# A change to a kernel

A Trainium2 kernel in raw Bass. Each change is traced through the code before it is run; then its result is given, and at the end why.

## The inputs

From the reference program:

~~~python
kernel_name = 'mk_conv_seq_d2_conv_nchw256_1a2510'
~~~

The reference program's inputs, by name, type and shape:

~~~text
x: float32 [8, 256, 56, 56]
L0_conv_theta_w: float32 [128, 256]
L0_conv_theta_b: float32 [128]
L0_conv_phi_w: float32 [128, 256]
L0_conv_phi_b: float32 [128]
L0_conv_g_w: float32 [128, 256]
L0_conv_g_b: float32 [128]
L0_conv_out_w: float32 [256, 128]
L0_conv_out_b: float32 [256]
L0_conv_bn_gamma: float32 [256]
L0_conv_bn_beta: float32 [256]
L0_conv_bn_mean: float32 [256]
L0_conv_bn_var: float32 [256]
L1_conv_ln_g: float32 [256]
L1_conv_ln_b: float32 [256]
L1_conv_skip_scale: float32 [1]
L1_conv_proj_W: float32 [256, 256]
L1_conv_proj_b: float32 [256]
L1_conv_in_W: float32 [64, 128]
L1_conv_conv_W: float32 [128, 1, 3, 3]
L1_conv_conv_b: float32 [128]
L1_conv_x_proj_W: float32 [4, 36, 128]
L1_conv_dt_W: float32 [4, 128, 4]
L1_conv_dt_b: float32 [4, 128]
L1_conv_A_logs: float32 [512, 16]
L1_conv_Ds: float32 [512]
L1_conv_onorm_g: float32 [128]
L1_conv_onorm_b: float32 [128]
L1_conv_out_W: float32 [128, 64]
~~~

## The kernel

This version passes the check below. Parts that the changes do not touch are left out, as marked.

~~~python
from contextlib import ExitStack
import concourse.bass as bass
from concourse import mybir
F32 = mybir.dt.float32
BF16 = mybir.dt.bfloat16
ALU = mybir.AluOpType
ACT = mybir.ActivationFunctionType
AX = mybir.AxisListType.X
P = 128
B, C, H, W = 8, 256, 56, 56
L = H * W
CH = 8 * W
NC = L // CH
HP, WP = H + 2, W + 2
LP = HP * WP
DI = 128
DM = 64
BR = C // DM
K, N, R = 4, 16, 4
NT = C // P
MT = 112
NM = L // MT
UNITS = B * BR
PAIRS = N // 2
ROUNDS = K * NC
EPS = 1e-5
SMALL = 2.0 ** -8
COLS = ["theta_b", "phi_b", "g_b", "conv_b", "onorm_g", "onorm_b", "skip", "eps", "small"]
COL = {n: i for i, n in enumerate(COLS)}
NCOLS = len(COLS)
for _name, _width in (("out_b", NT), ("gamma", NT), ("beta", NT), ("mean", NT), ("var", NT), ("ln_g", NT),
                      ("ln_b", NT), ("proj_b", NT), ("dt_b", K), ("Ds", K), ("A_logs", K * N)):
    COL[_name] = NCOLS
    NCOLS += _width
TABLES = "natural_log_exp_and_others"
ORDER = [0, 2, 1, 3]
def done(rate, t, i=0):
    return t * rate + (rate + i + 1)
def build(nc, d):
    with ExitStack() as top:
        def sem(name):
            return top.enter_context(nc.semaphore(name))
        def sb(name, shape, dt=F32, scope=top):
            return scope.enter_context(nc.sbuf_tensor(name, shape, dt))
        cols = sb("cols", [P, NCOLS])
        ident = sb("ident", [P, P])
        ones = sb("ones", [P, P])
        ones_di = sb("ones_di", [P, P])
        ones_c = sb("ones_c", [P, P])
        ones3 = sb("ones3", [3, MT], BF16)
        neg_conv_b = sb("neg_conv_b", [P, 1])
        A = sb("A", [P, K * N])
        Ds_sum = sb("Ds_sum", [P, 1])
        dt_shift = sb("dt_shift", [P, K])
        ln_small = sb("ln_small", [P, 2])
        bn_scale = sb("bn_scale", [P, NT])
        bn_shift = sb("bn_shift", [P, NT])
        def col(name, i=0):
            return cols[:, COL[name] + i:COL[name] + i + 1]
        loaded = sem("loaded")
# ... lines 61 to 65 left out
        def passing(eng, name):
            eng.sem_inc(passed[name], 1)
        def rated(name, rate):
            credit[name] = (sem(name), rate)
            return credit[name][0]
# ... lines 71 to 78 left out
        with ExitStack() as s:
# ... lines 80 to 85 left out
            pw = s.enter_context(nc.psum_tensor("pw", [P, K, P], F32))
# ... lines 87 to 127 left out
            h_s = rated("h_s", N)
            c_mm = rated("c_mm", PAIRS)
            p_s = rated("p_s", PAIRS)
            y_mm = rated("y_mm", PAIRS)
            yev = rated("yev", 1)
            bc_mm = rated("bc_mm", 1)
            bc_hi = rated("bc_hi", 1)
            bc_r = rated("bc_r", 1)
            bc_mid = rated("bc_mid", 1)
            bc_lo = rated("bc_lo", 1)
            dt_mm = rated("dt_mm", 1)
            dt_abs = rated("dt_abs", 1)
            dt_relu = rated("dt_relu", 1)
            dt_e = rated("dt_e", 1)
            dt_c = rated("dt_c", 2)
            dt_s = rated("dt_s", 2)
            dt_p = rated("dt_p", 1)
            dt_d = rated("dt_d", 2)
# ... lines 146 to 180 left out
            def _(sp):
                for dst, src in ((cols[:], d["cols"]), (ident[:], d["ident"]), (sel[:], d["sel"]),
                                 (xp[:], d["xp"]), (xdt[:], d["xdt"]), (dtw[:], d["dtw"]),
                                 (inw[:], d["inw2"]), (taps[:], d["taps"]), (w_out[:], d["out_W"]),
                                 (w_proj[:], d["proj_W"].rearrange("(t p) o -> p t o", p=P)),
                                 (w_thph[:], d["thph"].rearrange("(t p) a o -> p t a o", p=P)),
                                 (w_o[:], d["w_o"])):
                    sp.dma_start(dst, src).then_inc(loaded, 16)
            @block.gpsimd
            def _(pool):
                pool.memset(ones[:], 1.0)
                pool.memset(ones_di[:], 1.0 / DI)
                pool.memset(ones_c[:], 1.0 / C)
                pool.memset(ones3[:], 1.0)
                for s_, rate in credit.values():
                    pool.sem_inc(s_, rate)
            @block.tensor
            def _(pe):
                pe.wait_ge(loaded, 16 * 12)
                for k in range(K):
                    mm = pe.matmul(pw[:, k, :], xdt[:, k, :], dtw[:, k, :], start=True, stop=True)
                mm.then_inc(made_pe, 1)
            @block.scalar
            def _(act):
                act.preload_act_table_set(TABLES)
                act.wait_ge(loaded, 16 * 12)
                act.activation(A[:], cols[:, COL["A_logs"]:COL["A_logs"] + K * N], ACT.Exp)\
                   .then_inc(made_act, 1)
                act.activation(tmp[:, 0:NT], cols[:, COL["var"]:COL["var"] + NT], ACT.Ln, bias=col("eps"))\
                   .then_inc(made_act, 1)
                act.activation(ln_small[:, 0:1], col("small"), ACT.Ln, bias=1.0).then_inc(made_act, 1)
                act.wait_ge(made_act, 3)
                act.activation(tmp[:, 2:2 + NT], tmp[:, 0:NT], ACT.Exp, scale=-0.5).then_inc(made_act, 1)
            @block.vector
            def _(dve):
                step = [0]
                def chained(ins):
                    step[0] += 1
                    ins.then_inc(made, 1)
                    dve.wait_ge(made, step[0])
# ... lines 221 to 224 left out
                for j in range(6):
                    dve.tensor_tensor(w_conv[:, j, :], inw[:], taps[:, j, :], ALU.mult)
                dve.tensor_scalar(neg_conv_b[:], col("conv_b"), -1.0, None, ALU.mult)
                chained(dve.tensor_reduce(Ds_sum[:], cols[:, COL["Ds"]:COL["Ds"] + K], AX, ALU.add))
                dve.wait_ge(made_act, 4)
                chained(dve.tensor_scalar(ln_small[:, 1:2], ln_small[:, 0:1], -1.0, None, ALU.mult))
                chained(dve.tensor_scalar(dt_shift[:], cols[:, COL["dt_b"]:COL["dt_b"] + K], ln_small[:, 0:1],
                                          None, ALU.subtract))
                chained(dve.tensor_scalar(A[:], A[:], -1.0, None, ALU.mult))
                g0, b0, m0, o0 = (COL[n] for n in ("gamma", "beta", "mean", "out_b"))
                chained(dve.tensor_tensor(bn_scale[:], cols[:, g0:g0 + NT], tmp[:, 2:2 + NT], ALU.mult))
                chained(dve.tensor_tensor(bn_shift[:], cols[:, o0:o0 + NT], cols[:, m0:m0 + NT], ALU.subtract))
                chained(dve.tensor_tensor(bn_shift[:], bn_shift[:], bn_scale[:], ALU.mult))
                chained(dve.tensor_tensor(bn_shift[:], bn_shift[:], cols[:, b0:b0 + NT], ALU.add))
                dve.wait_ge(made_pe, 1)
                chained(dve.tensor_copy(w_dt[:], pw[:]))
        with ExitStack() as s:
# ... lines 242 to 262 left out
            pp = s.enter_context(nc.psum_tensor("pp", [P, 8, 512], F32))
# ... lines 264 to 285 left out
            def _(pe):
                def scores_t(b, c, m):
                    pe.wait_ge(ex, done(NM, b * NC + c, m - 4))
                    pe.matmul(pp[0:MT, m % 4, 0:CH], ph[:, m * MT:(m + 1) * MT], th[:, bass.ds(c * CH, CH)],
                              start=True, stop=False)
                    pe.matmul(pp[0:MT, m % 4, 0:CH], ones3[:], nrow[:, bass.ds(c * CH, CH)],
                              start=False, stop=True).then_inc(st_mm, 1)
                def weigh(g, m):
                    pe.wait_ge(ex, done(NM, g, m))
                    if m == 0:
                        pe.wait_ge(t0_s, done(1, g - 1))
                    pe.matmul(T, gT[:, m, :], pex[:, m % 4, :], start=(m == 0), stop=(m == NM - 1))\
                      .then_inc(av, 1)
                def chain(g, step):
# ... lines 300 to 311 left out
                    if step == 10:
                        pe.wait_ge(sq_s, done(1, g))
                        pe.matmul(M1, ones_c[:], sq[:, 0, :], start=True, stop=False)
                        pe.matmul(M1, ones_c[:], sq[:, 1, :], start=False, stop=True).then_inc(var_mm, 1)
                def chunk(b, c, chained):
                    g = b * NC + c
                    for m in range(NM + 2):
                        if m < NM:
                            scores_t(b, c, m)
                        if chained:
                            chain(g - 1, m)
                        if m >= 2:
                            weigh(g, m - 2)
# ... lines 325 to 402 left out
                def chunk(b, c, chained):
                    g = b * NC + c
                    for m in range(NM):
                        act.wait_ge(st_mm, done(NM, g, m))
                        act.wait_ge(av, done(NM, g, m - 4))
                        act.wait_ge(acc_s, done(NM, g, m - 4))
                        act.activation(pex[:, m % 4, :], pp[0:MT, m % 4, 0:CH], ACT.Exp, scale=scale)\
                           .then_inc(ex, 1)
                        if chained:
                            chain(g - 1, c - 1, m)
# ... lines 413 to 430 left out
            def _(pool):
                with pool.Fori(0, B * NC) as g:
                    pool.wait_ge(rs_s, done(1, g))
                    pool.wait_ge(xn_s, done(1, g - 1))
                    for t in range(NT):
                        ins = pool.tensor_tensor(xh[:, t, :], xc[:, t, :], rs[:], ALU.mult)
                    ins.then_inc(xh_s, 1)
            @block.vector
            def _(dve):
# ... lines 440 to 457 left out
                def chunk(b, c, chained):
                    g = b * NC + c
                    for m in range(NM):
                        dve.wait_ge(ex, done(NM, g, m))
                        if m == 0:
                            dve.wait_ge(den_mm, done(1, g - 1))
                            dve.tensor_copy(acc[:], pex[:, 0, :]).then_inc(acc_s, 1)
                        else:
                            dve.wait_ge(acc_s, done(NM, g, m - 1))
                            dve.tensor_tensor(acc[:], acc[:], pex[:, m % 4, :], ALU.add).then_inc(acc_s, 1)
                        if chained:
                            chain(g - 1, m)
                with dve.Fori(0, B) as b:
                    with dve.Fori(0, NC) as c:
                        dve.wait_ge(ph_mm, done(1, b * NC + c))
                        dve.tensor_scalar(ph[:, bass.ds(c * CH, CH)], pp[:, 1, 0:CH], col("phi_b"), None,
                                          ALU.add).then_inc(ph_ev, 1)
                    with dve.Fori(0, NC) as c:
                        for j in range(7):
                            dve.wait_ge(s_mm, done(7, b * NC + c, j))
                            bank = 4 * (j % 2)
                            dve.tensor_reduce(mx[:, bass.ds(c, 1), 4 * j:4 * j + 4].rearrange("p a n -> p (a n)"),
                                              pp[0:MT, bank:bank + 4, 0:CH], AX, ALU.max).then_inc(s_max, 1)
                    dve.wait_ge(s_max, done(7, b * NC + (NC - 1), 6))
                    dve.tensor_reduce(mxr[:], mx[:].rearrange("p c n -> p n c"), AX, ALU.max).then_inc(mx_red, 1)
                    dve.wait_ge(mx_t, done(1, b))
                    dve.wait_ge(a_nm, 48 * b)
                    mt = pp[0:NM, 5, 0:MT]
                    dve.tensor_scalar(nh[:, 0, :], mt, -1.0, None, ALU.mult).then_inc(nm_sp, 1)
                    dve.wait_ge(nm_sp, done(5, b, 0))
                    dve.scalar_tensor_tensor(nr[:, 0, :], mt, -1.0, nh[:, 0, :], ALU.mult, ALU.subtract)\
# ... lines 489 to 491 left out
                    dve.wait_ge(nm_sp, done(5, b, 2))
                    dve.tensor_tensor(nr[:, 1, :], nr[:, 0, :], nh[:, 1, :], ALU.subtract).then_inc(nm_sp, 1)
                    dve.wait_ge(nm_sp, done(5, b, 3))
                    dve.tensor_copy(nh[:, 2, :], nr[:, 1, :]).then_inc(nm_sp, 1)
# ... lines 496 to 500 left out
        with ExitStack() as s:
# ... lines 502 to 507 left out
            bc3 = sb("bc3", [P, 2, CH], BF16, scope=s)
            bcr = sb("bcr", [P, CH], scope=s)
# ... lines 510 to 512 left out
            dr = sb("dr", [P, CH], scope=s)
# ... lines 514 to 525 left out
            e_ps = s.enter_context(nc.psum_tensor("e_ps", [P, 2, 512], F32))
            b_ps = s.enter_context(nc.psum_tensor("b_ps", [P, 2, 512], F32))
            c_ps = s.enter_context(nc.psum_tensor("c_ps", [P, 2, 512], F32))
            y_ps = s.enter_context(nc.psum_tensor("y_ps", [P, 512], F32))
            m_ps = s.enter_context(nc.psum_tensor("m_ps", [P, 512], F32))
            Y, M = y_ps[:, 0:CH], m_ps[:, 0:CH]
            block = s.enter_context(nc.Block())
            def natural(q, c):
                return c if q in (0, 1) else NC - 1 - c
            def source(q, c):
                return (xN if q in (0, 2) else xT)[:, bass.ds(natural(q, c) * CH, CH)]
            def sections(eng, body):
                with eng.Fori(0, UNITS) as u:
                    for i, q in enumerate(ORDER):
                        with eng.Fori(0, NC // 2) as c2:
                            for a in (0, 1):
                                c = c2 * 2 + a
                                body(u, u * ROUNDS + c + i * NC, (i * NC + a) % 2, q, c, q, c + 1, i)
                        body(u, u * ROUNDS + (i + 1) * NC - 1, (i * NC + NC - 1) % 2, q, NC - 1,
                             ORDER[(i + 1) % K], 0, i)
            @block.sync
            def _(sp):
                def load_conv(u):
                    src = d["xn"][bass.ds(u * DM, DM)]
                    sp.dma_start(xc_pad[0:DM, :], src).then_inc(c_load, 16)
                    sp.dma_start(xc_pad[DM:P, 0:LP - 1], src[:, 1:LP]).then_inc(c_load, 16)
                def store_tail(u):
                    for c in range(NC):
                        sp.wait_ge(l_bo, done(1, u * NC + c))
                        sp.dma_start(d["bo"][bass.ds(u * DM, DM), c * CH:(c + 1) * CH], bo[:, c % 2, :])\
                          .then_inc(b_store, 16)
# ... lines 557 to 570 left out
            def _(pe):
                def b_pair(t, s, par):
                    pe.wait_ge(b_cp, done(8, t, s - 1))
                    n = 2 * (s % 8)
                    pe.matmul(b_ps[:, 0, 0:CH], sel[:, n, :], bc3[:, par, :], start=True, stop=True)
                    pe.matmul(b_ps[:, 1, 0:CH], sel[:, n + 1, :], bc3[:, par, :], start=True, stop=True)\
                      .then_inc(b_mm, 1)
                def c_pair(t, s, par):
                    pe.wait_ge(p_s, done(8, t, s - 1))
                    n = N + 2 * (s % 8)
                    pe.matmul(c_ps[:, 0, 0:CH], sel[:, n, :], bc3[:, par, :], start=True, stop=True)
                    pe.matmul(c_ps[:, 1, 0:CH], sel[:, n + 1, :], bc3[:, par, :], start=True, stop=True)\
                      .then_inc(c_mm, 1)
                def y_sum(t, s):
                    pe.wait_ge(p_s, done(8, t, s))
                    if s == 0:
                        pe.wait_ge(yev, done(1, t - 1))
                    for i in (0, 1):
                        mm = pe.matmul(Y, ident[:], prod[:, s % 2, i, :], start=(s == 0 and i == 0),
                                       stop=(s == PAIRS - 1 and i == 1))
                    mm.then_inc(y_mm, 1)
                def prep_bc(t, q, c):
                    pe.wait_ge(dt_relu, done(1, t - 1))
                    pe.wait_ge(dt_abs, done(1, t - 1))
                    pe.matmul(M, w_bc[:, q, :], source(q, c), start=True, stop=True).then_inc(bc_mm, 1)
                def prep_dt(t, q, c):
                    pe.wait_ge(bc_hi, done(1, t))
                    pe.wait_ge(bc_r, done(1, t))
                    pe.matmul(M, w_dt[:, q, :], source(q, c), start=True, stop=True).then_inc(dt_mm, 1)
                def m_free(t):
                    if t is not None:
                        pe.wait_ge(dt_relu, done(1, t))
                        pe.wait_ge(dt_abs, done(1, t))
                def conv(v, c, part, t=None):
                    rows = xc_pad[:].rearrange("p (h w) -> p h w", w=WP)
                    for j in part:
                        if j == 0:
                            m_free(t)
                            pe.wait_ge(cv_e, done(1, v - 1))
                        dy, dx = j % 3, 0 if j < 3 else 2
                        mm = pe.matmul(M, w_conv[:, j, :], rows[:, bass.ds(c * 8 + dy, 8), dx:dx + W],
                                       start=(j == 0), stop=(j == 5))
                        if j == 5:
                            mm.then_inc(cv_mm, 1)
                def tail_mean(v, c, t=None):
                    m_free(t)
                    pe.wait_ge(l_yc, done(1, v - 1))
                    pe.matmul(M, ones_di[:], ya[:, bass.ds(c * CH, CH)], start=True, stop=True)\
                      .then_inc(l_mean, 1)
                def tail_var(v, t=None):
                    m_free(t)
                    pe.wait_ge(l_ln, done(1, v - 1))
                    pe.wait_ge(l_sq, done(1, v))
                    pe.matmul(M, ones_di[:], ysq[:], start=True, stop=True).then_inc(l_var, 1)
                def tail_out(v, t=None):
                    m_free(t)
                    pe.wait_ge(l_bo, done(1, v - 1))
                    pe.wait_ge(l_yg, done(1, v))
                    pe.matmul(m_ps[0:DM, 0:CH], w_out[:], yg[:], start=True, stop=True).then_inc(l_out, 1)
                def body(u, t, par, q, c, nq, n_c, sec):
                    last = isinstance(c, int)
                    v, v1 = u * NC, (u + 1) * NC
                    for s in range(1, 9):
                        if s == 7:
                            pe.wait_ge(bc_lo, done(1, t + 1))
                        b_pair(t, s + 1, par if s < 7 else 1 - par)
                        y_sum(t, s - 1)
                        c_pair(t, s, par if s < 8 else 1 - par)
                        if s == 1:
                            if sec == 0:
                                pe.wait_ge(l_yc, done(1, v + c - 1))
                                pe.wait_ge(l_bo, done(1, v - 1))
                                pe.wait_ge(x_s, done(1, v + (NC - 1)))
                            if sec == 1:
                                pe.wait_ge(l_ln, done(1, v + c - 1))
                                pe.wait_ge(l_yc, done(1, v + (NC - 1)))
                                if last:
                                    pe.wait_ge(xt_s, done(1, v + (NC - 2)))
                            if sec == 2:
                                pe.wait_ge(cv_e, done(1, v1 + c - 1))
                                pe.wait_ge(l_ln, done(1, v + (NC - 1)))
                                pe.wait_ge(xt_s, done(1, v + (NC - 1)))
                            if sec == 3:
                                pe.wait_ge(l_bo, done(1, v + c - 1))
                                pe.wait_ge(cv_e, done(1, v1 + (NC - 1)))
                                if last:
                                    pe.wait_ge(x_s, done(1, v1 + (NC - 2)))
                            prep_bc(t + 1, nq, n_c)
                        if s == 2:
                            prep_dt(t + 1, nq, n_c)
                        if s == 5 and sec == 0:
                            tail_mean(v + c, c, t + 1)
                        if s == 5 and sec == 1:
                            tail_var(v + c, t + 1)
                        if s == 5 and sec == 3:
                            tail_out(v + c, t + 1)
                        if s in (5, 6, 7) and sec == 2:
                            conv(v1 + c, c, (2 * (s - 5), 2 * (s - 5) + 1), t + 1)
# ... lines 669 to 673 left out
                pe.wait_ge(x_s, done(1, NC - 1))
                prep_bc(0, ORDER[0], 0)
                prep_dt(0, ORDER[0], 0)
                pe.wait_ge(bc_lo, done(1, 0))
                b_pair(-1, 8, 0)
                b_pair(-1, 9, 0)
                c_pair(-1, 8, 0)
                with pe.Fori(0, UNITS) as u:
                    for i, q in enumerate(ORDER):
                        if i == 2:
                            pe.wait_ge(c_load, 32 * u + 64)
                            passing(pe, "pe")
                        with pe.Fori(0, NC // 2) as c2:
# ... lines 687 to 701 left out
            def _(act):
                act.preload_act_table_set(TABLES)
                def b_copy(t, s):
                    act.wait_ge(b_mm, done(8, t, s))
                    act.wait_ge(dbu_s, done(8, t, s - 4))
                    act.copy(bs[:, s % 4, :, :], b_ps[:, :, 0:CH]).then_inc(b_cp, 1)
                def decay(t, s, q, par):
                    for i in (0, 1):
                        n = 2 * (s % 8) + i
                        act.wait_ge(h_s, done(16, t, 2 * s + i - 2))
                        act.activation(e_ps[:, n % 2, 0:CH], dl[:, par, :], ACT.Exp,
                                       scale=A[:, q * N + n:q * N + n + 1]).then_inc(e_s, 1)
                def prep(t, q, par, s):
                    if s == 1:
                        act.wait_ge(bc_mm, done(1, t))
                        act.wait_ge(c_mm, done(8, t - 2, 7))
                        act.copy(bc3[:, par, :], M).then_inc(bc_hi, 1)
                    if s == 2:
                        act.wait_ge(bc_r, done(1, t))
                        act.copy(bc3[64:P, par, :], bcr[64:P, :]).then_inc(bc_mid, 1)
                    if s == 3:
                        act.wait_ge(dt_mm, done(1, t))
                        act.activation(da[:], M, ACT.Abs, bias=col("dt_b", q)).then_inc(dt_abs, 1)
                        act.wait_ge(dt_abs, done(1, t))
                        act.activation(da[:], da[:], ACT.Exp, scale=-1.0).then_inc(dt_e, 1)
                    if s == 5:
                        act.wait_ge(dt_c, done(2, t, 1))
                        act.activation(da[:], dw[:], ACT.Exp, scale=-0.5).then_inc(dt_s, 1)
                        act.activation(dn[:], dq[:], ACT.Ln, bias=1.0).then_inc(dt_s, 1)
                def conv(v, c):
                    at = bass.ds(c * CH, CH)
                    act.wait_ge(cv_mm, done(1, v))
                    passing(act, "act")
                    act.activation(xN[:, at], M, ACT.Identity, bias=col("conv_b")).then_inc(cv_u, 1)
                    act.activation(sg[:, at], M, ACT.Exp, bias=neg_conv_b[:], scale=-1.0).then_inc(cv_e, 1)
                    act.wait_ge(cv_e, done(1, v))
                    passing(act, "act")
                    act.activation(sg[:, at], sg[:, at], ACT.Ln, bias=1.0).then_inc(cv_l, 1)
                    act.wait_ge(cv_l, done(1, v))
                    passing(act, "act")
                    act.activation(sg[:, at], sg[:, at], ACT.Exp, scale=-1.0).then_inc(cv_s, 1)
                def tail_sq(v, c):
                    act.wait_ge(l_yc, done(1, v))
                    act.wait_ge(l_var, done(1, v - 1))
                    passing(act, "act")
                    act.activation(ysq[:], yc[:, bass.ds(c * CH, CH)], ACT.Square).then_inc(l_sq, 1)
                def tail_rs(v):
                    act.wait_ge(l_var, done(1, v))
                    act.wait_ge(l_yn, done(1, v - 1))
                    act.activation(yrs[:], M, ACT.Ln, bias=col("eps")).then_inc(l_ln, 1)
                    act.wait_ge(l_ln, done(1, v))
                    act.activation(yrs[:], yrs[:], ACT.Exp, scale=-0.5).then_inc(l_rs, 1)
                def tail_affine(v, c):
                    act.wait_ge(l_yn, done(1, v))
                    act.wait_ge(l_out, done(1, v - 1))
                    passing(act, "act")
                    act.activation(yg[:], yc[:, bass.ds(c * CH, CH)], ACT.Identity, bias=col("onorm_b"),
                                   scale=col("onorm_g")).then_inc(l_yg, 1)
                def transpose_x(c):
                    passing(act, "act")
                    act.copy(xT[:, bass.ds(c * CH, CH)].rearrange("p (w h) -> p w h", h=H),
                             xN[:].rearrange("p (h w) -> p w h", w=W)[:, bass.ds(c * 8, 8), :]).then_inc(xt_s, 1)
                def body(u, t, par, q, c, nq, n_c, sec):
                    for s in range(1, 9):
                        if s == 8:
                            act.wait_ge(dt_d, done(2, t + 1, 1))
                        decay(t, s, q if s < 8 else nq, par if s < 8 else 1 - par)
                        b_copy(t, s + 1)
                        if sec == 1 and s == 1:
                            transpose_x(c)
                        prep(t + 1, nq, 1 - par, s)
                        if sec == 1 and s == 2:
                            tail_sq(u * NC + c, c)
                        if sec == 1 and s == 7:
                            tail_rs(u * NC + c)
                        if sec == 2 and s == 8:
                            conv((u + 1) * NC + c, c)
                        if sec == 3 and s == 2:
                            tail_affine(u * NC + c, c)
                with act.Fori(0, NC) as c:
                    conv(c, c)
                for s in (1, 2, 3, 5):
                    prep(0, ORDER[0], 0, s)
                act.wait_ge(dt_d, done(2, 0, 1))
                b_copy(-1, 8)
                decay(-1, 8, ORDER[0], 0)
                b_copy(-1, 9)
                sections(act, body)
                with act.Fori(0, NC) as c:
                    tail_sq(c + UNITS * NC, c)
                    tail_rs(c + UNITS * NC)
                with act.Fori(0, NC) as c:
                    tail_affine(c + UNITS * NC, c)
            @block.gpsimd
            def _(pool):
                def delta_b_u(t, s, par):
                    pool.wait_ge(b_cp, done(8, t, s))
                    pool.wait_ge(h_s, done(16, t, 2 * (s - 4) + 1))
                    pool.tensor_tensor(dbu[:, s % 4, :, :], bs[:, s % 4, :, :],
                                       du[:, par:par + 1, :].to_broadcast([P, 2, CH]), ALU.mult).then_inc(dbu_s, 1)
                def prep(t, q, c, par, s):
                    if s == 6:
                        pool.wait_ge(dt_s, done(2, t, 1))
                        pool.tensor_tensor(dw[:], dw[:], da[:], ALU.mult).then_inc(dt_p, 1)
                        pool.tensor_tensor(dn[:], dn[:], dr[:], ALU.add).then_inc(dt_d, 1)
                        pool.wait_ge(dt_d, done(2, t, 0))
                        pool.wait_ge(e_s, done(16, t - 2, 15))
                        pool.tensor_tensor(dl[:, par, :], dn[:], dw[:], ALU.add).then_inc(dt_d, 1)
                        pool.wait_ge(dt_d, done(2, t, 1))
                        passing(pool, "pool")
                        pool.tensor_tensor(du[:, par, :], dl[:, par, :], source(q, c), ALU.mult).then_inc(dt_u, 1)
                def silu(v, c):
                    at = bass.ds(c * CH, CH)
                    pool.wait_ge(cv_s, done(1, v))
                    passing(pool, "pool")
                    pool.tensor_tensor(xN[:, at], xN[:, at], sg[:, at], ALU.mult).then_inc(x_s, 1)
                def tail_norm(v, c):
                    at = bass.ds(c * CH, CH)
                    pool.wait_ge(l_rs, done(1, v))
                    passing(pool, "pool")
                    pool.tensor_tensor(yc[:, at], yc[:, at], yrs[:], ALU.mult).then_inc(l_yn, 1)
                def body(u, t, par, q, c, nq, n_c, sec):
                    for s in range(1, 9):
                        if s == 7:
                            pool.wait_ge(dt_u, done(1, t + 1))
                        delta_b_u(t, s + 1, par if s < 7 else 1 - par)
                        if sec == 1 and s == 6:
                            pool.wait_ge(xt_s, done(1, u * NC + c))
                        if sec == 3 and s == 6:
                            pool.wait_ge(x_s, done(1, (u + 1) * NC + c))
                        prep(t + 1, nq, n_c, 1 - par, s)
                        if sec == 1 and s == 8:
                            tail_norm(u * NC + c, c)
                        if sec == 3 and s == 2:
                            silu((u + 1) * NC + c, c)
                with pool.Fori(0, NC) as c:
                    silu(c, c)
                pool.wait_ge(x_s, done(1, NC - 1))
                prep(0, ORDER[0], 0, 0, 6)
                pool.wait_ge(dt_u, done(1, 0))
                delta_b_u(-1, 8, 0)
                delta_b_u(-1, 9, 0)
                sections(pool, body)
                with pool.Fori(0, NC) as c:
                    tail_norm(c + UNITS * NC, c)
            @block.vector
            def _(dve):
                def scan(t, s, i, q, first):
                    n = 2 * (s % 8) + i
                    dve.wait_ge(e_s, done(16, t, 2 * s + i))
                    if i == 0:
                        dve.wait_ge(dbu_s, done(8, t, s))
                    a, b, o = e_ps[:, n % 2, 0:CH], dbu[:, s % 4, i, :], h[:, n, :]
                    last = CH - 1
                    if q >= 2:
                        a, b, o, last = a[:, ::-1], b[:, ::-1], o[:, ::-1], 0
                    dve.tensor_tensor_scan(o, a, b, 0.0 if first else h[:, n, last:last + 1],
                                           ALU.mult, ALU.add).then_inc(h_s, 1)
                def product(t, s):
                    dve.wait_ge(c_mm, done(8, t, s))
                    dve.wait_ge(h_s, done(16, t, 2 * s + 1))
                    dve.wait_ge(y_mm, done(8, t, s - 2))
                    n = 2 * (s % 8)
                    dve.tensor_tensor(prod[:, s % 2, :, :], h[:, n:n + 2, :], c_ps[:, :, 0:CH], ALU.mult)\
                       .then_inc(p_s, 1)
                def prep(t, q, par, s):
                    if s == 1:
                        dve.wait_ge(bc_hi, done(1, t))
                        dve.tensor_tensor(bcr[64:P, :], m_ps[64:P, 0:CH], bc3[64:P, par, :], ALU.subtract)\
                           .then_inc(bc_r, 1)
                    if s == 3:
                        dve.wait_ge(bc_mid, done(1, t))
                        dve.tensor_tensor(bc3[96:P, par, :], bcr[96:P, :], bc3[96:P, par, :], ALU.subtract)\
                           .then_inc(bc_lo, 1)
                        dve.wait_ge(dt_abs, done(1, t))
                        dve.tensor_scalar(dr[:], M, dt_shift[:, q:q + 1], ln_small[:, 1:2], ALU.add, ALU.max)\
                           .then_inc(dt_relu, 1)
                    if s == 4:
                        dve.wait_ge(dt_e, done(1, t))
                        dve.tensor_scalar(dq[:], da[:], SMALL, None, ALU.max).then_inc(dt_c, 1)
                        dve.tensor_scalar(dw[:], da[:], SMALL, None, ALU.min).then_inc(dt_c, 1)
                def add_y(t, q, c):
                    dve.wait_ge(y_mm, done(8, t, 7))
                    passing(dve, "dve")
                    p = natural(q, c)
                    if q in (0, 2):
                        to, y = ya[:, bass.ds(p * CH, CH)], Y
                    else:
                        to = ya[:].rearrange("p (h w) -> p w h", w=W)[:, bass.ds(p * 8, 8), :]
                        y = Y.rearrange("p (w h) -> p w h", h=H)
                    if q == 0:
                        ins = dve.scalar_tensor_tensor(to, source(q, c), Ds_sum[:], y, ALU.mult, ALU.add)
                    else:
                        ins = dve.tensor_tensor(to, to, y, ALU.add)
                    ins.then_inc(yev, 1)
                def tail_centre(v, c):
                    at = bass.ds(c * CH, CH)
                    dve.wait_ge(l_mean, done(1, v))
                    dve.tensor_tensor(yc[:, at], ya[:, at], M, ALU.subtract).then_inc(l_yc, 1)
                def add_skip(v, c, slot):
                    dve.wait_ge(l_out, done(1, v))
                    dve.wait_ge(b_store, 16 * v)
                    skip = xs_pad[:].rearrange("p (h w) -> p h w", w=WP)[:, bass.ds(c * 8 + 1, 8), 1:1 + W]
                    dve.scalar_tensor_tensor(bo[:, slot, :].rearrange("p (h w) -> p h w", w=W), skip,
                                             cols[0:DM, COL["skip"]:COL["skip"] + 1],
                                             m_ps[0:DM, 0:CH].rearrange("p (h w) -> p h w", w=W),
                                             ALU.mult, ALU.add).then_inc(l_bo, 1)
                def body(u, t, par, q, c, nq, n_c, sec):
                    last = isinstance(c, int)
                    for s in range(1, 9):
                        sq_, first = (q, False) if s < 8 else (nq, last)
                        scan(t, s, 0, sq_, first)
                        if s < 8:
                            product(t, s - 1)
                        scan(t, s, 1, sq_, first)
                        if s == 7:
                            product(t, 7)
                            if last:
                                edge = CH - 1 if nq < 2 else 0
                                dve.wait_ge(p_s, done(8, t, 7))
                                dve.memset(h[:, 2:N, edge:edge + 1], 0.0).then_inc(h_zero, 1)
                        if s == 8 and last:
                            dve.wait_ge(h_zero, done(K, u, sec))
                        prep(t + 1, nq, 1 - par, s)
                        if sec == 0 and s == 6:
                            tail_centre(u * NC + c, c)
                        if sec == 3 and s == 7:
                            add_skip(u * NC + c, c, (par + 1) % 2)
                    add_y(t, q, c)
                dve.memset(xc_pad[DM:P, LP - 1:LP], 0.0)
                dve.memset(h[:], 0.0)
                dve.memset(ya[:], 0.0).then_inc(zeroed, 1)
                dve.wait_ge(zeroed, 2)
                for s in (1, 3, 4):
                    prep(0, ORDER[0], 0, s)
                scan(-1, 8, 0, ORDER[0], True)
                scan(-1, 8, 1, ORDER[0], True)
                with dve.Fori(0, UNITS) as u:
                    for i, q in enumerate(ORDER):
                        if i == 3:
# ... lines 942 to 954 left out
        with ExitStack() as s:
# ... lines 956 to 961 left out
            fp = s.enter_context(nc.psum_tensor("fp", [P, 8, 512], F32))
# ... lines 963 to 966 left out
            G = 2 * NC
            def turns(eng, first, second):
                first(0, 0, 0, 0, 0)
                with eng.Fori(0, B // 2) as b2:
                    for j in range(G):
                        n = j + 1
                        nb = (b2 * 2 + n // NC) % B if n == G else b2 * 2 + n // NC
                        first(b2 * G + n, n % 2, b2 * NC + n // 2, nb, n % NC)
                        second(b2 * G + j, j % 2, b2 * NC + j // 2, b2 * 2 + j // NC, j % NC)
            @block.sync
            def _(sp):
                def first(g, p, i, b, c):
                    if not isinstance(g, int):
                        sp.wait_ge(f_cen, done(1, g - 2))
                    sp.dma_start(xb[:, p, :, :], d["bo"][bass.ds(b * C + DM, C), c * CH:(c + 1) * CH]
                                 .rearrange("(t p) l -> p t l", p=P)).then_inc(f_load[p], 16)
                def second(g, p, i, b, c):
                    sp.wait_ge(f_oa, done(1, g))
                    sp.wait_ge(f_ov, done(1, g))
                    sp.dma_start(d["out"][bass.ds(b, 1), :, c * CH:(c + 1) * CH]
                                 .rearrange("a (t p) l -> p (a t) l", p=P), f_o[:, p, :, :]).then_inc(f_store[p], 16)
# ... lines 988 to 993 left out
                def first(g, p, i, b, c):
                    pe.wait_ge(f_load[p], 16 * i + 16)
                    for t in range(NT):
                        mm = pe.matmul(mean(p), ones_c[:], xb[:, p, t, :], start=(t == 0), stop=(t == NT - 1))
                    mm.then_inc(f_mean, 1)
                def second(g, p, i, b, c):
                    pe.wait_ge(f_sqr, done(1, g))
                    for t in range(NT):
                        mm = pe.matmul(var(p), ones_c[:], f_sq[:, t, :], start=(t == 0), stop=(t == NT - 1))
                    mm.then_inc(f_var, 1)
                    pe.wait_ge(f_aff, done(1, g))
                    for o in range(NT):
                        for t in range(NT):
                            mm = pe.matmul(res(p, o), w_proj[:, t, o * P:(o + 1) * P], f_xn[:, p, t, :],
                                           start=(t == 0), stop=(t == NT - 1))
                    mm.then_inc(f_mm, 1)
                turns(pe, first, second)
            @block.vector
            def _(dve):
                def first(g, p, i, b, c):
                    dve.wait_ge(f_mean, done(1, g))
                    for t in range(NT):
                        ins = dve.tensor_tensor(f_xc[:, p, t, :], xb[:, p, t, :], mean(p), ALU.subtract)
                    ins.then_inc(f_cen, 1)
                def second(g, p, i, b, c):
                    dve.wait_ge(f_mm, done(1, g))
                    dve.wait_ge(f_store[p], 16 * i)
                    dve.tensor_scalar(f_o[:, p, 1, :], res(p, 1), col("proj_b", 1), None, ALU.add)\
                       .then_inc(f_ov, 1)
                turns(dve, first, second)
            @block.scalar
            def _(act):
                act.preload_act_table_set(TABLES)
                def first(g, p, i, b, c):
                    pass
                def second(g, p, i, b, c):
                    act.wait_ge(f_cen, done(1, g))
                    act.activation(f_sq[:], f_xc[:, p, :, :], ACT.Square).then_inc(f_sqr, 1)
                    act.wait_ge(f_var, done(1, g))
                    act.activation(f_rs[:, p, :], var(p), ACT.Ln, bias=col("eps")).then_inc(f_ln, 1)
                    act.wait_ge(f_ln, done(1, g))
                    act.activation(f_rs[:, p, :], f_rs[:, p, :], ACT.Exp, scale=-0.5).then_inc(f_rsd, 1)
# ... lines 1036 to 1046 left out
            def _(pool):
                with pool.Fori(0, B * NC // 2) as g2:
                    for p in (0, 1):
                        g = g2 * 2 + p
                        pool.wait_ge(f_rsd, done(1, g))
                        pool.wait_ge(f_mm, done(1, g - 2))
                        for t in range(NT):
                            ins = pool.tensor_tensor(f_xn[:, p, t, :], f_xc[:, p, t, :], f_rs[:, p, :], ALU.mult)
                        ins.then_inc(f_nrm, 1)
def kernel(**inputs):
# ... lines 1057 to 1061 left out
    def tiles(v):
        return np.asarray(v, f).reshape(-1, P).T
# ... lines 1064 to 1098 left out
    d = {n[3:]: nc.dram_tensor(n, v.shape, mybir.dt.from_np(v.dtype), kind="ExternalInput").ap()
         for n, v in arrays.items()}
    d["xn"] = nc.dram_tensor("scratch_xn", (B * C, LP), F32, kind="Internal").ap()
    d["bo"] = nc.dram_tensor("scratch_bo", ((UNITS + 1) * DM, L), F32, kind="Internal").ap()
    d["out"] = nc.dram_tensor("out", (B, C, L), F32, kind="ExternalOutput").ap()
# ... lines 1104 to 1107 left out
~~~

## The check

Each version is built for the chip and then run in the instruction-level simulator with its race detector on. The run must end, and the outputs must be finite and agree with the reference within bounds. A version can fail by a data race, a semaphore race, a deadlock, NaN or inf, wrong values, a read of memory that it has not written, or a refusal by the build. The simulator fills memory that was never written with NaN and refuses most reads of bytes that still belong to an earlier tile. The race detector takes semaphore waits and drains, with what follows from them, as order. Queue order serves between TensorE's matmuls and transposes, except in the row-tile case below; on another engine it does not order a compute instruction's write after an earlier compute instruction's read, whatever the distance. It also counts as data races, when nothing orders them, two engines on one PSUM bank and 32-partition quadrant, reads included; two matmuls from different row tiles of one tiling mode into one bank and quadrant; and two Pool instructions in which different Q7 cores both read or both write the same 16 partitions, the cores being counted from each operand's start partition. A wait on an engine's compute instruction covers its earlier compute instructions. Most reads of SBUF or PSUM bytes last written under another tensor's name are refused, padding included.

## Change 1, to the kernel above

~~~diff
--- before.py
+++ after.py
@@ -51,7 +51,6 @@
         neg_conv_b = sb("neg_conv_b", [P, 1])
         A = sb("A", [P, K * N])
         Ds_sum = sb("Ds_sum", [P, 1])
-        dt_shift = sb("dt_shift", [P, K])
         ln_small = sb("ln_small", [P, 2])
         bn_scale = sb("bn_scale", [P, NT])
         bn_shift = sb("bn_shift", [P, NT])
@@ -131,11 +130,13 @@
             y_mm = rated("y_mm", PAIRS)
             yev = rated("yev", 1)
             bc_mm = rated("bc_mm", 1)
+            bc_f = rated("bc_f", 1)
             bc_hi = rated("bc_hi", 1)
             bc_r = rated("bc_r", 1)
             bc_mid = rated("bc_mid", 1)
             bc_lo = rated("bc_lo", 1)
             dt_mm = rated("dt_mm", 1)
+            dt_x = rated("dt_x", 1)
             dt_abs = rated("dt_abs", 1)
             dt_relu = rated("dt_relu", 1)
             dt_e = rated("dt_e", 1)
@@ -228,8 +229,6 @@
                 chained(dve.tensor_reduce(Ds_sum[:], cols[:, COL["Ds"]:COL["Ds"] + K], AX, ALU.add))
                 dve.wait_ge(made_act, 4)
                 chained(dve.tensor_scalar(ln_small[:, 1:2], ln_small[:, 0:1], -1.0, None, ALU.mult))
-                chained(dve.tensor_scalar(dt_shift[:], cols[:, COL["dt_b"]:COL["dt_b"] + K], ln_small[:, 0:1],
-                                          None, ALU.subtract))
                 chained(dve.tensor_scalar(A[:], A[:], -1.0, None, ALU.mult))
                 g0, b0, m0, o0 = (COL[n] for n in ("gamma", "beta", "mean", "out_b"))
                 chained(dve.tensor_tensor(bn_scale[:], cols[:, g0:g0 + NT], tmp[:, 2:2 + NT], ALU.mult))
@@ -590,17 +589,14 @@
                                        stop=(s == PAIRS - 1 and i == 1))
                     mm.then_inc(y_mm, 1)
                 def prep_bc(t, q, c):
-                    pe.wait_ge(dt_relu, done(1, t - 1))
-                    pe.wait_ge(dt_abs, done(1, t - 1))
+                    pe.wait_ge(dt_x, done(1, t - 1))
                     pe.matmul(M, w_bc[:, q, :], source(q, c), start=True, stop=True).then_inc(bc_mm, 1)
                 def prep_dt(t, q, c):
-                    pe.wait_ge(bc_hi, done(1, t))
-                    pe.wait_ge(bc_r, done(1, t))
+                    pe.wait_ge(bc_f, done(1, t))
                     pe.matmul(M, w_dt[:, q, :], source(q, c), start=True, stop=True).then_inc(dt_mm, 1)
                 def m_free(t):
                     if t is not None:
-                        pe.wait_ge(dt_relu, done(1, t))
-                        pe.wait_ge(dt_abs, done(1, t))
+                        pe.wait_ge(dt_x, done(1, t))
                 def conv(v, c, part, t=None):
                     rows = xc_pad[:].rearrange("p (h w) -> p h w", w=WP)
                     for j in part:
@@ -631,11 +627,14 @@
                     last = isinstance(c, int)
                     v, v1 = u * NC, (u + 1) * NC
                     for s in range(1, 9):
-                        if s == 7:
+                        if s == 6:
                             pe.wait_ge(bc_lo, done(1, t + 1))
-                        b_pair(t, s + 1, par if s < 7 else 1 - par)
-                        y_sum(t, s - 1)
+                        if s == 8:
+                            y_sum(t, 7)
+                        b_pair(t, s + 2, par if s < 6 else 1 - par)
                         c_pair(t, s, par if s < 8 else 1 - par)
+                        if s < 8:
+                            y_sum(t, s - 1)
                         if s == 1:
                             if sec == 0:
                                 pe.wait_ge(l_yc, done(1, v + c - 1))
@@ -677,6 +676,7 @@
                 pe.wait_ge(bc_lo, done(1, 0))
                 b_pair(-1, 8, 0)
                 b_pair(-1, 9, 0)
+                b_pair(-1, 10, 0)
                 c_pair(-1, 8, 0)
                 with pe.Fori(0, UNITS) as u:
                     for i, q in enumerate(ORDER):
@@ -712,18 +712,21 @@
                         act.activation(e_ps[:, n % 2, 0:CH], dl[:, par, :], ACT.Exp,
                                        scale=A[:, q * N + n:q * N + n + 1]).then_inc(e_s, 1)
                 def prep(t, q, par, s):
-                    if s == 1:
+                    if s == 2:
                         act.wait_ge(bc_mm, done(1, t))
+                        act.copy(bcr[:], M).then_inc(bc_f, 1)
                         act.wait_ge(c_mm, done(8, t - 2, 7))
-                        act.copy(bc3[:, par, :], M).then_inc(bc_hi, 1)
-                    if s == 2:
-                        act.wait_ge(bc_r, done(1, t))
-                        act.copy(bc3[64:P, par, :], bcr[64:P, :]).then_inc(bc_mid, 1)
+                        act.wait_ge(bc_f, done(1, t))
+                        act.copy(bc3[:, par, :], bcr[:]).then_inc(bc_hi, 1)
                     if s == 3:
                         act.wait_ge(dt_mm, done(1, t))
                         act.activation(da[:], M, ACT.Abs, bias=col("dt_b", q)).then_inc(dt_abs, 1)
+                        act.activation(dr[:], M, ACT.Identity, bias=col("dt_b", q)).then_inc(dt_x, 1)
                         act.wait_ge(dt_abs, done(1, t))
                         act.activation(da[:], da[:], ACT.Exp, scale=-1.0).then_inc(dt_e, 1)
+                    if s == 4:
+                        act.wait_ge(bc_r, done(1, t))
+                        act.copy(bc3[64:P, par, :], bcr[64:P, :]).then_inc(bc_mid, 1)
                     if s == 5:
                         act.wait_ge(dt_c, done(2, t, 1))
                         act.activation(da[:], dw[:], ACT.Exp, scale=-0.5).then_inc(dt_s, 1)
@@ -766,7 +769,7 @@
                         if s == 8:
                             act.wait_ge(dt_d, done(2, t + 1, 1))
                         decay(t, s, q if s < 8 else nq, par if s < 8 else 1 - par)
-                        b_copy(t, s + 1)
+                        b_copy(t, s + 2)
                         if sec == 1 and s == 1:
                             transpose_x(c)
                         prep(t + 1, nq, 1 - par, s)
@@ -780,12 +783,13 @@
                             tail_affine(u * NC + c, c)
                 with act.Fori(0, NC) as c:
                     conv(c, c)
-                for s in (1, 2, 3, 5):
+                for s in (2, 3, 4, 5):
                     prep(0, ORDER[0], 0, s)
                 act.wait_ge(dt_d, done(2, 0, 1))
                 b_copy(-1, 8)
                 decay(-1, 8, ORDER[0], 0)
                 b_copy(-1, 9)
+                b_copy(-1, 10)
                 sections(act, body)
                 with act.Fori(0, NC) as c:
                     tail_sq(c + UNITS * NC, c)
@@ -800,9 +804,10 @@
                     pool.tensor_tensor(dbu[:, s % 4, :, :], bs[:, s % 4, :, :],
                                        du[:, par:par + 1, :].to_broadcast([P, 2, CH]), ALU.mult).then_inc(dbu_s, 1)
                 def prep(t, q, c, par, s):
-                    if s == 6:
+                    if s == 5:
                         pool.wait_ge(dt_s, done(2, t, 1))
                         pool.tensor_tensor(dw[:], dw[:], da[:], ALU.mult).then_inc(dt_p, 1)
+                        pool.wait_ge(dt_relu, done(1, t))
                         pool.tensor_tensor(dn[:], dn[:], dr[:], ALU.add).then_inc(dt_d, 1)
                         pool.wait_ge(dt_d, done(2, t, 0))
                         pool.wait_ge(e_s, done(16, t - 2, 15))
@@ -822,12 +827,12 @@
                     pool.tensor_tensor(yc[:, at], yc[:, at], yrs[:], ALU.mult).then_inc(l_yn, 1)
                 def body(u, t, par, q, c, nq, n_c, sec):
                     for s in range(1, 9):
-                        if s == 7:
+                        if s == 6:
                             pool.wait_ge(dt_u, done(1, t + 1))
-                        delta_b_u(t, s + 1, par if s < 7 else 1 - par)
-                        if sec == 1 and s == 6:
+                        delta_b_u(t, s + 2, par if s < 6 else 1 - par)
+                        if sec == 1 and s == 5:
                             pool.wait_ge(xt_s, done(1, u * NC + c))
-                        if sec == 3 and s == 6:
+                        if sec == 3 and s == 5:
                             pool.wait_ge(x_s, done(1, (u + 1) * NC + c))
                         prep(t + 1, nq, n_c, 1 - par, s)
                         if sec == 1 and s == 8:
@@ -837,10 +842,11 @@
                 with pool.Fori(0, NC) as c:
                     silu(c, c)
                 pool.wait_ge(x_s, done(1, NC - 1))
-                prep(0, ORDER[0], 0, 0, 6)
+                prep(0, ORDER[0], 0, 0, 5)
                 pool.wait_ge(dt_u, done(1, 0))
                 delta_b_u(-1, 8, 0)
                 delta_b_u(-1, 9, 0)
+                delta_b_u(-1, 10, 0)
                 sections(pool, body)
                 with pool.Fori(0, NC) as c:
                     tail_norm(c + UNITS * NC, c)
@@ -865,21 +871,20 @@
                     dve.tensor_tensor(prod[:, s % 2, :, :], h[:, n:n + 2, :], c_ps[:, :, 0:CH], ALU.mult)\
                        .then_inc(p_s, 1)
                 def prep(t, q, par, s):
-                    if s == 1:
+                    if s == 3:
                         dve.wait_ge(bc_hi, done(1, t))
-                        dve.tensor_tensor(bcr[64:P, :], m_ps[64:P, 0:CH], bc3[64:P, par, :], ALU.subtract)\
+                        dve.tensor_tensor(bcr[64:P, :], bcr[64:P, :], bc3[64:P, par, :], ALU.subtract)\
                            .then_inc(bc_r, 1)
-                    if s == 3:
-                        dve.wait_ge(bc_mid, done(1, t))
-                        dve.tensor_tensor(bc3[96:P, par, :], bcr[96:P, :], bc3[96:P, par, :], ALU.subtract)\
-                           .then_inc(bc_lo, 1)
-                        dve.wait_ge(dt_abs, done(1, t))
-                        dve.tensor_scalar(dr[:], M, dt_shift[:, q:q + 1], ln_small[:, 1:2], ALU.add, ALU.max)\
-                           .then_inc(dt_relu, 1)
                     if s == 4:
                         dve.wait_ge(dt_e, done(1, t))
                         dve.tensor_scalar(dq[:], da[:], SMALL, None, ALU.max).then_inc(dt_c, 1)
                         dve.tensor_scalar(dw[:], da[:], SMALL, None, ALU.min).then_inc(dt_c, 1)
+                        dve.tensor_scalar(dr[:], dr[:], ln_small[:, 0:1], ln_small[:, 1:2], ALU.subtract, ALU.max)\
+                           .then_inc(dt_relu, 1)
+                    if s == 5:
+                        dve.wait_ge(bc_mid, done(1, t))
+                        dve.tensor_tensor(bc3[96:P, par, :], bcr[96:P, :], bc3[96:P, par, :], ALU.subtract)\
+                           .then_inc(bc_lo, 1)
                 def add_y(t, q, c):
                     dve.wait_ge(y_mm, done(8, t, 7))
                     passing(dve, "dve")
@@ -932,7 +937,7 @@
                 dve.memset(h[:], 0.0)
                 dve.memset(ya[:], 0.0).then_inc(zeroed, 1)
                 dve.wait_ge(zeroed, 2)
-                for s in (1, 3, 4):
+                for s in (3, 4, 5):
                     prep(0, ORDER[0], 0, s)
                 scan(-1, 8, 0, ORDER[0], True)
                 scan(-1, 8, 1, ORDER[0], True)
~~~

### Trace

1. Hunks in order.
 - `dt_shift` (SBUF) and its DVE setup op go.
 - Semaphores `bc_f`, `dt_x` come, rate 1, credited by Pool through `credit.values()`.
 - PE: `prep_bc` and `m_free` wait on `dt_x`; `prep_dt` waits on `bc_f`.
 - PE body: `b_pair` runs at s+2, `bc_lo` wait at s==6, `y_sum` follows `c_pair` except at s==8; prologue gains `b_pair(-1, 10, 0)`.
 - ACT: M is copied to `bcr[:]`, then `bcr` to `bc3`; Identity copies M to `dr`; `bc_mid` copy at s==4; `b_copy(t, s+2)`.
 - Pool: `delta_b_u(t, s+2)`, prep at s==5, new `dt_relu` wait.
 - DVE: `bc_r` at s==3 from `bcr`; `dt_relu` on `dr` in place at s==4; `bc_lo` at s==5.

2. Counts. `done(rate,t,i) = t*rate + rate + i + 1`; the credit gives t=-1 for free. `b_pair(-1,8)` is index 0 of t=0. Prologue issues indices 0,1,2; body t=0, s=1..8 issues s+2 = 3..10, which is t=0 indices 3..7 and t=1 indices 0..2. For t, s=6 is pair 8, first of t+1, so `par if s < 6 else 1 - par` agrees. `done(8,t,s)` with rate 8 matches `PAIRS`. ACT `b_copy` and Pool `delta_b_u` prologues also have three entries. Counts agree.

3. Is `delta_b_u(t, s+2)` within four `dbu` slots? It waits `h_s, done(16, t, 2*(s-4)+1)`: at body s it needs scan s-2 finished. `b_copy(t,s+2)` waits `dbu_s` at s-2. Slot rings of 4 hold. With `s % 4` and pair s+2, slot reuse is the pair s-2, whose scan is waited. Ordered.

4. Which `du` parity is read? Pair 8 at s==6 reads `du[1-par]`, written by Pool prep at s==5, after `delta_b_u(t,7)`, before s==6 with the `dt_u` wait. The old `du[1-par]` was read by round t-1 pairs on Pool itself. Those reads (last at t-1's s==5, pair 7) must precede the write at t's s==5. `dt_d` waits `e_s, done(16, t-2, 15)` with prep's t: for prep(t+1) that is e_s of t-1's last. The `h_s` wait in `delta_b_u(t,7)` at s=5 covers scan pair 3 of t, whose scan waited `dbu_s` of pair 3 of t, later on Pool than the t-1 reads. That orders the du read before the write.

5. `dl[1-par]` is written at s==5 by Pool and read by decay of t+1 from s==8. Old readers on ACT are decays of t-1 pairs, covered by `e_s done(16,t-1,15)`. ACT waits `dt_d done(2,t+1,1)` at s==8. Ordered.

6. `bc3[1-par]`: written by ACT at s==2 (`bc_hi`), after `c_mm done(8, t-1, 7)` (prep's t is t+1). Readers of that parity on PE: `b_pair` for t-1 and `c_pair` for t-1, last `c_pair(t-1,7)` at t-1's s==7. At s==8 of t-1, `c_pair` uses the other parity. `b_pair` of t-1 is issued earlier on PE. Covered. PE reads the new parity first at s==6 after `bc_lo(t+1)`. `bc_lo` follows `bc_mid`, which follows `bc_r`, which follows `bc_hi`; all covered.

7. `bcr`. ACT writes `bcr[:]` at s==2 of round t. Earlier readers: ACT copies of the previous round (`bc_hi`, `bc_mid`) and DVE `bc_lo` of the previous round at s==5 reading `bcr[96:P]`. What orders the ACT overwrite after DVE's `bc_lo(t)` (previous prep)? Before it ACT waits `bc_mm, done(1,t+1)`; PE issues that matmul in body t at s==1, after the `bc_lo, done(1,t)` wait at t-1's s==6. A wait passed before the matmul issues, so transitively ordered. ACT's own read of `bcr` for `bc_mid` is ordered by `bc_lo` waiting on `bc_mid`. `bc_hi` read precedes it too. DVE's in-place `bcr` write at `bc_r` likewise.
 The in-place subtract at s==3 writes `bcr[64:P]` after `bc_hi`, which is when ACT's copy has finished reading. Ordered.

8. Who else is on M's bank? `bc_f` copy reads M after `bc_mm`; `prep_dt` matmul waits `bc_f`. ACT Abs and Identity read M after `dt_mm`; `dt_x` is the later of the two, and a wait on it covers the earlier. DVE no longer reads M in prep. `prep_bc` in t waits `dt_x(t)` plus section waits for tails: sec 0 `l_yc`, sec 1 `l_ln`, sec 2 `cv_e`, sec 3 `l_bo` of the previous chunk. The conv's `cv_u` read of M precedes `cv_e` on ACT. M is closed.

9. `dr`. ACT writes `dr` at s==3 of round t. Old reader on Pool: `dn + dr` (prep t) in the previous round. What orders that? ACT waited `dt_d, done(2,t,1)` at its s==8 of t-1; the second `dt_d` follows the first on Pool. Ordered. In prologue ACT waits `dt_d done(2,0,1)` too. DVE `dt_relu` writes `dr` in place: it needs `dt_x`. At s==4 DVE waits `dt_e, done(1,t)`; `dt_e` follows `dt_x` in ACT's queue. A wait on an engine's compute instruction covers its earlier compute instructions, so ordered. Pool waits `dt_relu`. `da`: Abs to Exp has its wait.
 `dq`, `dw` writes at s==4: old reads by ACT Ln and Pool's add are before `dt_d(t,1)`, which reaches DVE through `dt_e`. `dn` and `da` likewise through ACT's s==8 wait.

10. Arithmetic: formerly max(M + dt_b - ln, -ln); now `dr` = M + dt_b, then subtract `ln_small[:,0:1]`, max with `ln_small[:,1:2]`. Same values. `ln_small` column pointers are both fp32. `bc3` is bf16 of fp32 `bcr`; the residual steps are the same. Operand partitions 64 and 96 starts match across inputs.

11. PE order: is there a deadlock? At s, PE does b_pair(s+2) [needs b_cp s+1], c_pair(s) [needs p_s s-1], y_sum(s-1) [needs p_s s-1]. `product(t,s-1)` on DVE needs `c_mm` s-1 (issued one step earlier) and `y_mm` s-3. Fine. At s==8: y_sum(7) comes first, then b_pair 10, c_pair 8, needing p_s 7; product(t,7) runs in DVE's s==7, needing c_mm 7 and y_mm 5, which are earlier. At s==7 y_sum(6) follows c_pair 7. Good. b_pair(10) at s==8 waits b_cp 9, from ACT at s==7. Fine.

12. Cross-engine prep cycle. PE s==6 waits `bc_lo(t+1)`, done by DVE at s==5 after scan(t,5) and product(t,4), needing ACT decay 5, `dbu_s` 5 (Pool s=3), c_mm 4. `bc_mid` is at ACT s==4, needing `bc_r` at DVE s==3, needing ACT's s==2. ACT s==4 runs decay 4 and `b_copy` 6, from PE s==4: all before PE s==6. ACT s==5 waits `dt_c` from DVE s==4. Pool s==5 needs `dt_s` at ACT s==5, whose `b_copy(7)` needs PE s==5 and `dbu_s` 3. ACT decay 5 second half needs h_s 9ths, from DVE s==4. DVE s==5 prep waits ACT s==4. No cycle.
 PE s==1/2: `prep_dt` waits `bc_f`, at ACT s==2 after `b_copy(4)` needing PE s==2's b_pair, earlier than prep_dt. ACT s==2's `c_mm done(8,t-1,7)` is past. PE s==3 runs after `bc_f`; ACT s==2 decay needs h_s from DVE scan 1, with c_pair 1 issued. DVE s==3 `bc_hi` from ACT s==2. Closed.
 PE s==5 tail_mean waits `dt_x(t+1)`, ACT s==3, fine; it then waits nothing cyclic.

13. Section extras with moved Pool prep. sec 1 s==5 waits `xt_s(c)`, ACT s==1. sec 3 s==5 waits `x_s`, Pool's own silu at s==2, needing `cv_s` from sec 2. The `source(q, c)` read of xT in prep at sec 1's end: PE's wait and Pool's wait for `xt_s` of u*NC+c, c=6 when last, cover natural order; q=1 then starts xT at sec 2 after all chunks. ORDER's second entry is q=2 (xN), third q=1 (xT, chunk 0 first, read in sec 1's last round): `transpose_x(6)` is in that round at s==1 and waited. Closed.

14. Prologue. ACT preps 2,3,4,5; DVE 3,4,5; Pool 5. PE waits `bc_lo(0)`, reached by ACT s=4 then DVE s=5. ACT s=4 waits `bc_r`, DVE s=3; DVE s=4 waits `dt_e`, ACT s=3; ACT s=5 `dt_c`. Runs. ACT b_copy(-1,10) needs b_pair 10, which waits `b_cp` 9 copied just before; slot wait credits `dbu_s` -1's. Pool `delta_b_u(-1,10)` fine. ACT's decay(-1,8) sits before it and needs only credited h_s. `b_copy` prologue before first `c_pair`: independent.

15. End. In the last body, b_pair 8..10 and prep for t+1 beyond the range now run an extra pair, like pairs 8, 9 before; the dropped lines 669 to 673, 687 to 701 and 942 to 954 hold the PE and DVE edges partly unseen, and nothing printed there counts pairs.

16. Order of `y_sum` against `add_y`: `yev` wait at s==0 only, `y_sum(t,0)` at s==1 after c_pair 1. add_y(t-1) on DVE precedes scan 1 of t; c_pair(1) waits `p_s` 0 from DVE s==1, after add_y(t-1). Good. `prod` slots: product waits `y_mm` s-2. Closed.

17. Weighing: no fault found. The riskiest new access is ACT's full write of `bcr` over DVE's late `bc_lo` read, closed by `pe.wait_ge(bc_lo, done(1, t + 1))` ahead of the next `bc_mm`; next is DVE's in-place `dr`, closed by `dve.wait_ge(dt_e, done(1, t))`. The forecast is a pass, with residual doubt in the unprinted edges.

Verdict before the run: it passes the check (chance of passing: 85 in 100).

### Result

The version passed the check.

## Why change 1 passed

A near version failed with a data race:

~~~text
RaceCondition: Single-core race (core 0)
READ(dr) without proper synchronization with prior op WRITE(dr) which is DVE instruction #2371, but this READ is only synchronized with DVE instructions through #2370.
Prior Instruction I-7397 : DVE TensorScalarPtr out=[dt.float32@dr_set:[[448, 128], [1, 448]]] in=[dt.float32@dr_set:[[448, 128], [1, 448]], dt.float32@ln_small_set:[[2, 128], [1, 1]], dt.float32@ln_small_set+1:[[2, 128], [1, 1]]] op0=AluOpType.subtract reverse0=False op1=AluOpType.max reverse1=False apply_transpose=False is_tensor_scalar_addr=False is_scalar_tensor_tensor=False is_tensor_tensor_scan=False negate_second_output=False  update:S[dt_relu]++1
[cut]
~~~

From that version to this one:

~~~diff
--- before.py
+++ after.py
@@ -808,4 +808,5 @@
                         pool.wait_ge(dt_s, done(2, t, 1))
                         pool.tensor_tensor(dw[:], dw[:], da[:], ALU.mult).then_inc(dt_p, 1)
+                        pool.wait_ge(dt_relu, done(1, t))
                         pool.tensor_tensor(dn[:], dn[:], dr[:], ALU.add).then_inc(dt_d, 1)
                         pool.wait_ge(dt_d, done(2, t, 0))
~~~

The easiest place to break is the hand-over of `dr` from DVE to Pool. In the old kernel `dt_relu` was issued at s==3, ahead of both `dt_c` ops. ACT waits `dt_c, done(2, t, 1)` before `dt_s`, and Pool waits `dt_s`, so that one wait also covered `dr`.

The change puts the `dr` op after both `dt_c` ops at s==4. The `dt_s` chain now reaches back only to the `dw` minimum. The added `pool.wait_ge(dt_relu, done(1, t))`, placed before `dn[:], dn[:], dr[:]`, closes the gap.

The near version differs only by that line. Its message names the write as a DVE subtract/max on `dr` with `update:S[dt_relu]++1`, instruction #2371, and says the read is synchronized only through #2370. #2370 is likely the second `dt_c` op. The reader is cut from the message; it is likely Pool's `dn + dr`, the only printed read of `dr` on another engine.

The deciding rule is the check's own: a wait on an engine's compute instruction covers its earlier compute instructions, not later ones. The message shows it applied.

On a chip. No chip run of this version is shown, and a pass in the simulator leaves that open.

The trace in hindsight. The forecast was right. Step 9 decided it, with "Pool waits `dt_relu`", though it did not say that the move behind `dt_c` made that wait necessary. Step 17 ranked `bcr` first and for `dr` cited only the ACT-to-DVE side.

Step 13 is false in "PE's wait and Pool's wait for `xt_s` of u*NC+c, c=6 when last": PE waits `v + (NC - 2)`, chunk 5; in that round only Pool waits for 6. Chunk 0 is read there, so order holds.

Step 10's "Same values" is false in fp32: M + (dt_b - ln) became (M + dt_b) - ln, equal only up to rounding.

Step 15 rested on left-out lines; the result settles its doubt for the simulator.

To carry over. When a producer is moved behind the instruction whose semaphore had covered it by engine order, check each consumer on another engine for a wait that still covers it, directly or through another engine's waits.
